# A change to a kernel

A Trainium2 kernel in Tile for eight cores. Each change is traced through the code before it is run; then its result is given, and at the end why.

## The reference

~~~python
import numpy as np
import jax
import jax.numpy as jnp
def _softmax(x, axis=-1):
    return jax.nn.softmax(x, axis=axis)
def _gelu(x):
    return jax.nn.gelu(x, approximate=True)
def _silu(x):
    return jax.nn.silu(x)
def _sigmoid(x):
    return jax.nn.sigmoid(x)
def _layernorm(x, axis=-1, eps=1e-5):
    m = jnp.mean(x, axis=axis, keepdims=True)
    v = jnp.var(x, axis=axis, keepdims=True)
    return (x - m) / jnp.sqrt(v + eps)
def _scatter_add(tgt, idx, src, axis=0):
    return tgt.at[idx].add(src)
def _segment_sum(src, seg, n):
    return jax.ops.segment_sum(src, seg, n)
kernel_name = 'mk_conv_seq_d1_conv_nhwc512_0f6552'
def setup_float32(seed: int = 0):
    np.random.seed(seed)
    _w = jnp.asarray
    def _rec_inputs():
        import jax
        import jax.numpy as jnp
        _gk = jax.random.key(0)
        x = -0.0001748 + 1 * jax.random.normal(jax.random.fold_in(_gk, 1), (16, 30, 30, 512), jnp.float32)
        return x
    x = _rec_inputs()
    def _L0_conv_setup():
        import jax, jax.numpy as jnp
        import numpy as np
        D_MODEL = 512
        NUM_HEADS = 8
        BIAS_SIZE = 2 * 30 - 1
        LN_EPS = 1e-05
        def _spatial_bias_matrix(spatial_bias, H, W):
            idx = jnp.arange(H * W)
            hh, ww = (idx // W, idx % W)
            dist = jnp.abs(hh[:, None] - hh[None, :]) + jnp.abs(ww[:, None] - ww[None, :])
            return spatial_bias[:, 0][dist]
        key = jax.random.key(0)
        ks = jax.random.split(key, 12)
        d = D_MODEL
        s = 1.0 / np.sqrt(d)
        inp = {'x': jax.random.normal(ks[0], (16, 30, 30, d), dtype=jnp.float32), 'wq': jax.random.normal(ks[1], (d, d), dtype=jnp.float32) * s, 'bq': jnp.zeros((d,), jnp.float32), 'wk': jax.random.normal(ks[2], (d, d), dtype=jnp.float32) * s, 'bk': jnp.zeros((d,), jnp.float32), 'wv': jax.random.normal(ks[3], (d, d), dtype=jnp.float32) * s, 'bv': jnp.zeros((d,), jnp.float32), 'wo': jax.random.normal(ks[4], (d, d), dtype=jnp.float32) * s, 'bo': jnp.zeros((d,), jnp.float32), 'ln_gamma': jnp.ones((d,), jnp.float32), 'ln_beta': jnp.zeros((d,), jnp.float32), 'spatial_bias': jax.random.normal(ks[5], (BIAS_SIZE, BIAS_SIZE), dtype=jnp.float32) * 0.02}
        return inp
    _L0_conv_all = _L0_conv_setup()
    _L0_conv_in = {k: v for k, v in _L0_conv_all.items() if k in ('wq', 'bq', 'wk', 'bk', 'wv', 'bv', 'wo', 'bo', 'ln_gamma', 'ln_beta', 'spatial_bias', )}
    del _L0_conv_all
    return {
        "x": x,
        "L0_conv_wq": _L0_conv_in["wq"],
        "L0_conv_bq": _L0_conv_in["bq"],
        "L0_conv_wk": _L0_conv_in["wk"],
        "L0_conv_bk": _L0_conv_in["bk"],
        "L0_conv_wv": _L0_conv_in["wv"],
        "L0_conv_bv": _L0_conv_in["bv"],
        "L0_conv_wo": _L0_conv_in["wo"],
        "L0_conv_bo": _L0_conv_in["bo"],
        "L0_conv_ln_gamma": _L0_conv_in["ln_gamma"],
        "L0_conv_ln_beta": _L0_conv_in["ln_beta"],
        "L0_conv_spatial_bias": _L0_conv_in["spatial_bias"],
    }
def reference_float32(x, L0_conv_wq, L0_conv_bq, L0_conv_wk, L0_conv_bk, L0_conv_wv, L0_conv_bv, L0_conv_wo, L0_conv_bo, L0_conv_ln_gamma, L0_conv_ln_beta, L0_conv_spatial_bias):
    import jax
    import jax.numpy as jnp
    def _L0_conv_ref(x, wq, bq, wk, bk, wv, bv, wo, bo, ln_gamma, ln_beta, spatial_bias):
        import jax, jax.numpy as jnp
        import numpy as np
        D_MODEL = 512
        NUM_HEADS = 8
        BIAS_SIZE = 2 * 30 - 1
        LN_EPS = 1e-05
        def _spatial_bias_matrix(spatial_bias, H, W):
            idx = jnp.arange(H * W)
            hh, ww = (idx // W, idx % W)
            dist = jnp.abs(hh[:, None] - hh[None, :]) + jnp.abs(ww[:, None] - ww[None, :])
            return spatial_bias[:, 0][dist]
        B, H, W, d_model = x.shape
        S = H * W
        d_k = d_model // NUM_HEADS
        x_seq = x.reshape(B, S, d_model)
        def proj(w, b):
            return (x_seq @ w + b).reshape(B, S, NUM_HEADS, d_k).transpose(0, 2, 1, 3)
        q = proj(wq, bq)
        k = proj(wk, bk)
        v = proj(wv, bv)
        scores = jnp.einsum('bhqd,bhkd->bhqk', q, k) / jnp.sqrt(jnp.float32(d_k))
        scores = scores + _spatial_bias_matrix(spatial_bias, H, W)[None, None]
        attn = jax.nn.softmax(scores, axis=-1)
        ctx = jnp.einsum('bhqk,bhkd->bhqd', attn, v)
        ctx = ctx.transpose(0, 2, 1, 3).reshape(B, S, d_model)
        out = ctx @ wo + bo
        resid = out + x_seq
        mu = jnp.mean(resid, axis=-1, keepdims=True)
        var = jnp.mean((resid - mu) ** 2, axis=-1, keepdims=True)
        out = (resid - mu) * jax.lax.rsqrt(var + LN_EPS) * ln_gamma + ln_beta
        return out.reshape(B, H, W, d_model)
    def _gn(v, G=32, eps=1e-5):
        B_, H_, W_, C_ = v.shape
        g = v.reshape(B_, H_, W_, G, C_ // G)
        m = jnp.mean(g, axis=(1, 2, 4), keepdims=True)
        s = jnp.var(g, axis=(1, 2, 4), keepdims=True)
        return ((g - m) / jnp.sqrt(s + eps)).reshape(v.shape)
    def _ln_c(v, eps=1e-6):
        m = jnp.mean(v, axis=-1, keepdims=True)
        s = jnp.var(v, axis=-1, keepdims=True)
        return (v - m) / jnp.sqrt(s + eps)
    def _ln_t(v, eps=1e-5):
        m = jnp.mean(v, axis=-1, keepdims=True)
        s = jnp.var(v, axis=-1, keepdims=True)
        return (v - m) / jnp.sqrt(s + eps)
    def _to_tokens(v):
        B_, H_, W_, C_ = v.shape
        return v.reshape(B_, H_ * W_, C_)
    def _from_tokens(t, like):
        return t.reshape(like.shape)
    x = _L0_conv_ref(x, L0_conv_wq, L0_conv_bq, L0_conv_wk, L0_conv_bk, L0_conv_wv, L0_conv_bv, L0_conv_wo, L0_conv_bo, L0_conv_ln_gamma, L0_conv_ln_beta, L0_conv_spatial_bias)
    return x
_drawn_inputs = setup_float32
def setup_float32(seed=0):
    import zlib
    import numpy as np
    out = dict(_drawn_inputs(seed))
    spreads = {'L0_conv_bq': (0.0, 0.8),
     'L0_conv_bk': (0.0, 2.0),
     'L0_conv_bv': (0.0, 0.1),
     'L0_conv_bo': (0.0, 0.1),
     'L0_conv_ln_gamma': (1.0, 0.2),
     'L0_conv_ln_beta': (0.0, 0.1)}
    factors = {'L0_conv_spatial_bias': 39.002}
    for name, (base, spread) in spreads.items():
        noise = np.random.default_rng([zlib.crc32(name.encode()), seed]).standard_normal(out[name].shape)
        drawn = base * np.exp(spread * noise) if base else spread * noise
        out[name] = jnp.asarray(drawn.astype(out[name].dtype))
    for name, factor in factors.items():
        out[name] = (out[name] * factor).astype(out[name].dtype)
    return out
def setup_inputs():
    return {k: jnp.asarray(v).astype(jnp.bfloat16) for k, v in setup_float32(0).items()}
def reference(**inputs):
    out = reference_float32(**{k: v.astype(jnp.float32) for k, v in inputs.items()})
    return jax.tree.map(lambda v: v.astype(jnp.bfloat16), out)
~~~

## The kernel

This version passes the check below.

~~~python
import numpy as np
import concourse.bass as bass
import concourse.masks as masks
from concourse import mybir
from concourse.libnrt import ArmIdentity, get_dma_mask_from_physical
ACT = mybir.ActivationFunctionType
OP = mybir.AluOpType
BF = mybir.dt.bfloat16
F32 = mybir.dt.float32
EPS = 1e-5
NTOK, D, NKT, G = 900, 512, 7, 30
CN = 450
QT = [(0, 128), (128, 128), (256, 128), (384, 66)]
def input_shard_spec():
    return {"x": (("core_a", "core_b", "hbm"), None, None, None)}
def _rank_table():
    arms = [ArmIdentity(k, n=128) for k in range(128)]
    return {a.logical: a for a in arms}
def kernel(tc, ins, outs):
    nc = tc.nc
    x = ins["x"][:].rearrange("b h w d -> (b h w) d")
    out = outs[0][:].rearrange("b h w d -> (b h w) d")
    W = {n: ins[f"L0_conv_w{n}"] for n in "qkvo"}
    B = {n: ins[f"L0_conv_b{n}"] for n in "qkvo"}
    sbias = ins["L0_conv_spatial_bias"]
    by_rank = _rank_table()
    PE, DVE, ACTE, POOL, SP = nc.tensor, nc.vector, nc.scalar, nc.gpsimd, nc.sync
    import contextlib
    with contextlib.ExitStack() as es:
        cst = es.enter_context(tc.tile_pool(name="cst", bufs=1))
        ppool = es.enter_context(tc.tile_pool(name="pp", bufs=24))
        wk2 = es.enter_context(tc.tile_pool(name="wk2", bufs=2))
        wk3 = es.enter_context(tc.tile_pool(name="wk3", bufs=3))
        ps_sc = es.enter_context(tc.tile_pool(name="ps_sc", bufs=2, space=bass.MemoryType.PSUM))
        ps_av = es.enter_context(tc.tile_pool(name="ps_av", bufs=2, space=bass.MemoryType.PSUM))
        ps_m = es.enter_context(tc.tile_pool(name="ps_m", bufs=2, space=bass.MemoryType.PSUM))
        dr = es.enter_context(tc.tile_pool(name="dr", bufs=1, space=bass.MemoryType.DRAM))
        land = dr.tile([8, 2 * NTOK, D], BF, name="land", addr_space="Local")
        HT = dr.tile([G, 59 * G], BF, name="HT", addr_space="Local")
        xn = [cst.tile([128, 8, D], BF, name=f"xn{b}") for b in range(2)]
        wt = {n: cst.tile([128, 4, D], BF, name=f"w{n}") for n in "qkvo"}
        z = cst.tile([G, G], BF, name="z")
        ACTE.dma_start(out=z[:], in_=bass.AP(sbias, 0, [[59, G], [59, G]]))
        def load_x(b, eng):
            for c in range(2):
                for qt, (q0, p) in enumerate(QT):
                    r0 = b * NTOK + c * CN + q0
                    eng.dma_start(out=xn[b][:p, c * 4 + qt, :], in_=x[r0:r0 + p, :])
        load_x(0, SP)
        for n in "qkv":
            ACTE.dma_start(out=wt[n][:], in_=W[n][:, :].rearrange("(t p) o -> p t o", p=128))
        bqk = {}
        for n in "qk":
            raw = cst.tile([128, 4], BF, name=f"b{n}r")
            POOL.dma_start(out=raw[:], in_=B[n][:].rearrange("(t p) -> p t", p=128))
            bqk[n] = cst.tile([128, 4], F32, name=f"b{n}f")
            DVE.tensor_copy(bqk[n][:], raw[:])
        bc = {}
        def bcast(name, src):
            t = cst.tile([128, D], BF, name=name)
            POOL.dma_start(out=t[:], in_=bass.AP(src, 0, [[0, 128], [1, D]]))
            bc[name] = t
        bcast("bv", B["v"])
        ident = cst.tile([128, 128], BF, name="ident")
        masks.make_identity(nc, ident[:])
        pm = np.zeros((G, 59), np.float32)
        for a in range(59):
            pm[abs(a - 29), a] = 1
        perm = cst.tile([G, 59], BF, name="perm")
        POOL.dma_start(out=perm[:], in_=nc.inline_tensor(pm, name="permc")[:, :])
        zp = ps_m.tile([59, G], F32, name="m")
        PE.matmul(zp[:], perm[:], z[:], start=True, stop=True)
        r = cst.tile([59, 59], BF, name="rtab")
        DVE.tensor_copy(r[:, 29:59], zp[:])
        DVE.tensor_copy(bass.AP(r[:].tensor, r[:].offset + 28, [list(r[:].ap[0]), [-1, 29]]), zp[:, 1:30])
        hm = cst.tile([59, G, G], BF, name="hm")
        DVE.tensor_copy(hm[:], bass.AP(r[:].tensor, r[:].offset + 29, [list(r[:].ap[0]), [-1, G], [1, G]]))
        hta = HT[:]
        ACTE.dma_start(out=bass.AP(hta.tensor, hta.offset, [[G, 59], [59 * G, G], [1, G]]), in_=hm[:])
        E = cst.tile([128, NKT, NTOK], BF, name="E")
        EL = cst.tile([32, NTOK], BF, name="EL")
        def load_E(t, eng):
            k, end = t * 128, t * 128 + 128
            while k < end:
                kh, kw = divmod(k, G)
                n = min(G - kw, end - k)
                eng.dma_start(
                    out=E[k - t * 128:k - t * 128 + n, t, :],
                    in_=bass.AP(hta.tensor, hta.offset + kw * 59 * G + (29 - kh) * G, [[59 * G, n], [1, NTOK]]))
                k += n
        for t in range(NKT):
            load_E(t, ACTE if t < 2 else SP)
        for h in range(8):
            SP.dma_start(out=EL[4 * h:4 * h + 4, :],
                         in_=bass.AP(hta.tensor, hta.offset + 26 * 59 * G, [[59 * G, 4], [1, NTOK]]))
        SP.dma_start(out=wt["o"][:], in_=W["o"][:, :].rearrange("(t p) o -> p t o", p=128))
        load_x(1, SP)
        bcast("bo", B["o"])
        bcast("ga", ins["L0_conv_ln_gamma"])
        bcast("be", ins["L0_conv_ln_beta"])
        mk = np.zeros((32, 8), np.float32)
        for h in range(8):
            mk[4 * h:4 * h + 4, h] = 1
        mask = cst.tile([32, 8], F32, name="mask")
        POOL.dma_start(out=mask[:], in_=nc.inline_tensor(mk, name="hmask")[:, :])
        neghalf = cst.tile([128, 1], F32, name="neghalf")
        POOL.memset(neghalf[:], -0.5)
        xT = [cst.tile([128, 4, NTOK], BF, name=f"xT{b}") for b in range(2)]
        QTt = [[cst.tile([128, NTOK], BF, name=f"Q{b}{j}") for j in range(4)] for b in range(2)]
        KTt = [[cst.tile([128, NTOK], BF, name=f"K{b}{j}") for j in range(4)] for b in range(2)]
        V = [cst.tile([128, NKT, 8, 66], BF, name=f"V{b}") for b in range(2)]
        VL = [cst.tile([128, 8, 66], BF, name=f"VL{b}") for b in range(2)]
        KL = [cst.tile([128, 4, 128], BF, name=f"KL{b}") for b in range(2)]
        PL = [cst.tile([128, CN], BF, name=f"PL{c}") for c in range(2)]
        R = cst.tile([128, 16, 8], F32, name="R")
        for b in range(2):
            POOL.memset(KL[b][:], 0.0)
            POOL.memset(VL[b][:], 0.0)
            POOL.memset(V[b][:, :, :, 64:65], 1.0)
            POOL.memset(PL[b][:], 0.0)
        POOL.memset(R[:], 1.0)
        def t_x(b, i):
            c, qt = divmod(i, 4)
            q0, p = QT[qt]
            ps = ps_m.tile([128, 4, 128], BF, name="m")
            for d in range(4):
                PE.transpose(ps[:, d, :p], xn[b][:p, i, 128 * d:128 * d + 128], ident[:p, :p])
            DVE.tensor_copy(xT[b][:, :, c * CN + q0:c * CN + q0 + p], ps[:, :, :p])
            POOL.tensor_tensor(xn[b][:p, i, :], xn[b][:p, i, :], bc["bo"][:p, :], OP.add)
        def proj(b, n, j, h):
            dst = (QTt if n == "q" else KTt)[b][j]
            ps = ps_m.tile([128, 512], F32, name="m")
            for d in range(4):
                PE.matmul(ps[:, :CN], wt[n][:, d, 128 * j:128 * j + 128], xT[b][:, d, h * CN:h * CN + CN],
                          start=d == 0, stop=d == 3)
            o = dst[:, h * CN:h * CN + CN]
            if n == "q":
                ACTE.activation(o, ps[:, :CN], ACT.Identity, bias=bqk[n][:, j:j + 1])
            else:
                DVE.tensor_scalar(o, ps[:, :CN], bqk[n][:, j:j + 1], None, OP.add)
                if h == 1:
                    for e in range(2):
                        POOL.tensor_copy(KL[b][64 * e:64 * e + 64, j, 8 * j + 4 * e:8 * j + 4 * e + 4],
                                         dst[64 * e:64 * e + 64, 896:900])
        bvv = bc["bv"][:].rearrange("p (h d) -> p h d", h=8)
        def vproj(b, t):
            ps = ps_m.tile([128, 512], F32, name="m")
            for d in range(4):
                PE.matmul(ps[:], xT[b][:, d, 128 * t:128 * t + 128], wt["v"][:, d, :], start=d == 0, stop=d == 3)
            DVE.tensor_tensor(V[b][:, t, :, 0:64], ps[:].rearrange("p (h d) -> p h d", h=8), bvv, OP.add)
        def vleft(b):
            xl = wk2.tile([128, 4, 32, 4], BF, name="xl")
            POOL.tensor_copy(xl[:], xT[b][:, :, 896:900].unsqueeze(2).to_broadcast([128, 4, 32, 4]))
            ps = ps_m.tile([128, 512], F32, name="m")
            for d in range(4):
                PE.matmul(ps[:], xl[:, d, :, :].rearrange("p a b -> p (a b)"), wt["v"][:, d, :], start=d == 0, stop=d == 3)
            tmp = wk2.tile([32, 8, 64], F32, name="vltmp")
            DVE.tensor_tensor(tmp[:], ps[0:32, :].rearrange("p (h d) -> p h d", h=8), bvv[0:32], OP.add)
            DVE.tensor_tensor(VL[b][0:32, :, 0:64], tmp[:], mask[:].unsqueeze(2).to_broadcast([32, 8, 64]), OP.mult)
            DVE.tensor_copy(VL[b][0:32, :, 64:65], mask[:].unsqueeze(2))
        def sleft(b, c):
            ps = ps_m.tile([128, 512], F32, name="m")
            for j in range(4):
                PE.matmul(ps[:, :CN], KL[b][:, j, :], QTt[b][j][:, c * CN:c * CN + CN], start=j == 0, stop=j == 3)
            p = PL[c]
            ACTE.activation(p[0:32, :], ps[0:32, :CN], ACT.Exp, scale=0.125)
            DVE.tensor_tensor(p[0:32, :], p[0:32, :], EL[:, c * CN:c * CN + CN], OP.mult)
        P = {}
        def score(u, kt):
            b, c, j = u
            ps = ps_sc.tile([128, 2, 512], F32, name="sc")
            for h in range(2):
                PE.matmul(ps[:, h, :CN], KTt[b][j][64 * h:64 * h + 64, 128 * kt:128 * kt + 128],
                          QTt[b][j][64 * h:64 * h + 64, c * CN:c * CN + CN], start=True, stop=True)
            p = ppool.tile([128, 2, CN], BF, name="P")
            P[u, kt] = p
            ACTE.activation(p[:], ps[:, :, :CN], ACT.Exp, scale=0.125)
            eng = POOL if kt in (2, 5) else DVE
            eng.tensor_tensor(p[:], p[:], E[:, kt, c * CN:c * CN + CN].unsqueeze(1).to_broadcast([128, 2, CN]), OP.mult)
        ctx = {}
        ctxT = {}
        uidx = {}
        def av(u, half):
            b, c, j = u
            if half == 0:
                ctx[u] = wk2.tile([128, 4, 128], BF, name="ctx")
            ps = ps_av.tile([128, 2, 2, 65], F32, name="av")
            for qi in range(2):
                q0, m = QT[2 * half + qi]
                PE.matmul(ps[:m, qi, :, :], PL[c][:, q0:q0 + m], VL[b][:, 2 * j:2 * j + 2, 0:65],
                          start=qi == 0, stop=False, skip_group_check=True)
            for qi in range(2):
                q0, m = QT[2 * half + qi]
                for h in range(2):
                    for kt in range(NKT):
                        PE.matmul(ps[:m, qi, h, :], P[u, kt][:, h, q0:q0 + m], V[b][:, kt, 2 * j + h, 0:65],
                                  start=False, stop=kt == NKT - 1, skip_group_check=True)
            ui = (b * 2 + c) * 4 + j
            rr = R[:, ui, 4 * half:4 * half + 4].rearrange("p (a h) -> p a h", a=2)
            groups = [(0, 2, 128)] if half == 0 else [(0, 1, 128), (1, 2, 66)]
            for a0, a1, m in groups:
                DVE.reciprocal(rr[:m, a0:a1, :], ps[:m, a0:a1, :, 64])
                DVE.tensor_tensor(
                    ctx[u][:m, 2 * half + a0:2 * half + a1, :].rearrange("p a (h d) -> p a h d", h=2),
                    ps[:m, a0:a1, :, 0:64],
                    rr[:m, a0:a1, :].unsqueeze(3).to_broadcast([m, a1 - a0, 2, 64]), OP.mult)
        def ctr(u):
            b, c, j = u
            if (b, c) not in ctxT:
                ctxT[b, c] = wk2.tile([128, 4, CN], BF, name="ctxT")
            ps = ps_m.tile([128, 512], BF, name="m")
            for qt, (q0, m) in enumerate(QT):
                PE.transpose(ps[:, q0:q0 + m], ctx[u][:m, qt, :], ident[:m, :m])
            DVE.tensor_copy(ctxT[b, c][:, j, :], ps[:, :CN])
        O = {}
        def oproj(b, c, qt):
            q0, m = QT[qt]
            if qt == 0:
                O[b, c] = (wk2.tile([128, 3, D], BF, name="o3"), wk2.tile([128, D], BF, name="o1"))
            ps = ps_m.tile([128, 512], F32, name="m")
            for j in range(4):
                PE.matmul(ps[:m, :], ctxT[b, c][:, j, q0:q0 + m], wt["o"][:, j, :], start=j == 0, stop=j == 3)
            rt = wk3.tile([128, D], F32, name="rt")
            DVE.tensor_tensor(rt[:m, :], ps[:m, :], xn[b][:m, c * 4 + qt, :], OP.add)
            st = wk3.tile([128, 6], F32, name="st")
            DVE.bn_stats(st[:m, :], rt[:m, :])
            mv = wk3.tile([128, 2], F32, name="mv")
            DVE.bn_aggr(mv[:m, :], st[:m, :])
            rs = wk3.tile([128, 1], F32, name="rs")
            POOL.tensor_scalar(rs[:m, :], mv[:m, 1:2], EPS, None, OP.add)
            POOL.tensor_tensor(rs[:m, :], rs[:m, :], neghalf[:m, :], OP.pow)
            yt = wk3.tile([128, D], BF, name="yt")
            DVE.tensor_scalar(yt[:m, :], rt[:m, :], mv[:m, 0:1], rs[:m, :], OP.subtract, OP.mult)
            o = O[b, c][0][:m, qt, :] if qt < 3 else O[b, c][1][:m, :]
            POOL.tensor_tensor(yt[:m, :], yt[:m, :], bc["ga"][:m, :], OP.mult)
            POOL.tensor_tensor(o, yt[:m, :], bc["be"][:m, :], OP.add)
        def send(cc, b, c):
            i = b * 2 + c
            o3, o1 = O[b, c]
            r0 = b * NTOK + c * CN
            for arm in tc.SwitchCoreId([mybir.EngineType.Pool, mybir.EngineType.SP], n=128):
                rank = arm.logical % 8
                base = arm.logical - rank
                if rank == 0:
                    if i == 0:
                        cc.wait_entry_barrier(synchronizes=[land[:]])
                    SP.dma_start(out=out[r0:r0 + 384, :].rearrange("(t p) d -> p t d", p=128), in_=o3[:])
                    SP.dma_start(out=out[r0 + 384:r0 + CN, :], in_=o1[:66, :])
                    cnt = sum(2 * get_dma_mask_from_physical(by_rank[base + k].pa.phys, arm.pa.phys).bit_count()
                              for k in range(1, 8))
                    cc.wait_inc(cc.sems[i], cnt, acquire=[land[:]])
                    for k in range(1, 8):
                        s0 = k * 2 * NTOK + r0
                        SP.dma_start(out=out[s0:s0 + CN, :], in_=land[k, r0:r0 + CN, :])
                else:
                    dst = by_rank[base].pa
                    kw = dict(remote_sem=cc.sems[i], pid=dst.pnc, routing_id=dst.rid,
                              dma_engine_mask=get_dma_mask_from_physical(arm.pa.phys, dst.phys))
                    cc.remote_dma(land[rank, r0:r0 + 384, :].rearrange("(t p) d -> p t d", p=128), o3[:], **kw)
                    cc.remote_dma(land[rank, r0 + 384:r0 + CN, :], o1[:66, :], **kw)
        units = [(b, c, j) for b in range(2) for c in range(2) for j in range(4)]
        kts = [(u, k) for u in units for k in range(NKT)]
        bursts = [kts[i:i + 2] for i in range(0, len(kts), 2)]
        unit_end = {u: (7 * i + 6) // 2 for i, u in enumerate(units)}
        unit_start = {u: (7 * i) // 2 for i, u in enumerate(units)}
        with tc.collective(replica_groups=[list(range(8))], shared_outs=[land[:]], sems=4) as cc:
            for t in range(NKT):
                pass
            with tc.manual_schedule(engines={mybir.EngineType.PE}):
                for i in range(8):
                    t_x(0, i)
                for h in range(2):
                    proj(0, "q", 0, h)
                    proj(0, "k", 0, h)
                for t in range(NKT):
                    ACTE.activation(E[:, t, :], E[:, t, :], ACT.Exp)
                ACTE.activation(EL[:], EL[:], ACT.Exp)
                F = []
                def add(dl, early, cost, fn, *a):
                    F.append((dl, early, cost, fn, a))
                def qk(b, j, dl, early):
                    for h in range(2):
                        add(dl, early, 0.95, proj, b, "k", j, h)
                    for h in range(2):
                        add(dl, early, 0.95, proj, b, "q", j, h)
                def after(u, lag):
                    return unit_end[u] + lag
                for j in range(1, 4):
                    qk(0, j, unit_start[(0, 0, j)] - 1, 0)
                for t in range(NKT):
                    add(unit_end[(0, 0, 1)], 0, 1.08, vproj, 0, t)
                add(unit_end[(0, 0, 1)], 0, 1.08, vleft, 0)
                for i in range(8):
                    add(unit_start[(0, 1, 2)], unit_start[(0, 0, 2)], 0.27, t_x, 1, i)
                for j in range(4):
                    qk(1, j, unit_start[(1, 0, j)] - 1, 0)
                for t in range(NKT):
                    add(unit_end[(1, 0, 1)], 0, 1.08, vproj, 1, t)
                add(unit_end[(1, 0, 1)], 0, 1.08, vleft, 1)
                for b in range(2):
                    for c in range(2):
                        add(unit_end[(b, c, 0)] + (7 if c == 0 else 2), unit_start[(b, c, 0)], 0.95, sleft, b, c)
                for u in units:
                    b, c, j = u
                    lag = 8 if (c == 0 and j == 0) else 7
                    dl = unit_end[u] + lag
                    add(dl, unit_end[u] + 1, 1.1, av, u, 0)
                    add(dl + 0.1, unit_end[u] + 1, 1.1, av, u, 1)
                    add(dl + 1.2, unit_end[u] + 2, 0.27, ctr, u)
                    if j == 3:
                        for qt in range(4):
                            add(dl + 4 + 3 * qt, unit_end[u] + 3, 1.08, oproj, b, c, qt)
                        add(dl + 4 + 9.5, unit_end[u] + 4, 0.0, send, cc, b, c)
                F.sort(key=lambda f: f[0])
                total = sum(f[2] for f in F)
                nb = len(bursts)
                done = 0.0
                for i, bu in enumerate(bursts):
                    for u, k in bu:
                        score(u, k)
                    target = total * (i + 1) / nb
                    while F:
                        forced = F[0][0] <= i
                        cand = next((f for f in F if f[1] <= i), None)
                        if forced:
                            f = F[0]
                        elif cand is not None and done < target and cand[0] < 10 ** 6:
                            f = cand
                        else:
                            break
                        F.remove(f)
                        done += f[2]
                        f[3](*f[4])
                for f in F:
                    f[3](*f[4])
~~~

## The check

Each version is built for the chip and then run in the instruction-level simulator with its race detector on. The run must end, and the outputs must be finite and agree with the reference within bounds. A version can fail by a data race, a semaphore race, a deadlock, NaN or inf, wrong values, a read of memory that it has not written, or a refusal by the build. The simulator fills memory that was never written with NaN and refuses most reads of bytes that still belong to an earlier tile. Tile gives a tile its slot at its first write; tiles of one tag take their slots in the order in which the code first writes them, while other ready work may be reordered; a deadlock over slots is found when the kernel is built.

## Change 1, to the kernel above

~~~diff
--- before.py
+++ after.py
@@ -32,8 +32,7 @@
         wk2 = es.enter_context(tc.tile_pool(name="wk2", bufs=2))
         wk3 = es.enter_context(tc.tile_pool(name="wk3", bufs=3))
         ps_sc = es.enter_context(tc.tile_pool(name="ps_sc", bufs=2, space=bass.MemoryType.PSUM))
-        ps_av = es.enter_context(tc.tile_pool(name="ps_av", bufs=2, space=bass.MemoryType.PSUM))
-        ps_m = es.enter_context(tc.tile_pool(name="ps_m", bufs=2, space=bass.MemoryType.PSUM))
+        ps_m = es.enter_context(tc.tile_pool(name="ps_m", bufs=4, space=bass.MemoryType.PSUM))
         dr = es.enter_context(tc.tile_pool(name="dr", bufs=1, space=bass.MemoryType.DRAM))
         land = dr.tile([8, 2 * NTOK, D], BF, name="land", addr_space="Local")
         HT = dr.tile([G, 59 * G], BF, name="HT", addr_space="Local")
@@ -43,68 +42,74 @@
         ACTE.dma_start(out=z[:], in_=bass.AP(sbias, 0, [[59, G], [59, G]]))
         def load_x(b, eng):
             for c in range(2):
-                for qt, (q0, p) in enumerate(QT):
-                    r0 = b * NTOK + c * CN + q0
-                    eng.dma_start(out=xn[b][:p, c * 4 + qt, :], in_=x[r0:r0 + p, :])
+                r0 = b * NTOK + c * CN
+                eng.dma_start(out=xn[b][:, c * 4:c * 4 + 3, :],
+                              in_=x[r0:r0 + 384, :].rearrange("(t p) d -> p t d", p=128))
+                eng.dma_start(out=xn[b][:66, c * 4 + 3, :], in_=x[r0 + 384:r0 + CN, :])
         load_x(0, SP)
-        for n in "qkv":
-            ACTE.dma_start(out=wt[n][:], in_=W[n][:, :].rearrange("(t p) o -> p t o", p=128))
+        def load_w(n, eng):
+            eng.dma_start(out=wt[n][:], in_=W[n][:, :].rearrange("(t p) o -> p t o", p=128))
+        load_w("q", ACTE)
+        load_w("k", ACTE)
+        load_w("v", SP)
+        warm = cst.tile([128, 512], BF, name="warm")
+        DVE.memset(warm[:], 0.0)
+        ident = cst.tile([128, 128], BF, name="ident")
+        masks.make_identity(nc, ident[:])
         bqk = {}
         for n in "qk":
             raw = cst.tile([128, 4], BF, name=f"b{n}r")
             POOL.dma_start(out=raw[:], in_=B[n][:].rearrange("(t p) -> p t", p=128))
             bqk[n] = cst.tile([128, 4], F32, name=f"b{n}f")
             DVE.tensor_copy(bqk[n][:], raw[:])
+        perm = cst.tile([G, 59], BF, name="perm")
+        POOL.memset(perm[:], 0.0)
+        for sgn in (1, -1):
+            POOL.affine_select(out=perm[:], in_=perm[:], compare_op=OP.not_equal, fill=1.0,
+                               base=-29 * sgn, pattern=[[sgn, 59]], channel_multiplier=-1)
         bc = {}
-        def bcast(name, src):
+        def bcast(name, src, eng):
             t = cst.tile([128, D], BF, name=name)
-            POOL.dma_start(out=t[:], in_=bass.AP(src, 0, [[0, 128], [1, D]]))
+            eng.dma_start(out=t[:], in_=bass.AP(src, 0, [[0, 128], [1, D]]))
             bc[name] = t
-        bcast("bv", B["v"])
-        ident = cst.tile([128, 128], BF, name="ident")
-        masks.make_identity(nc, ident[:])
-        pm = np.zeros((G, 59), np.float32)
-        for a in range(59):
-            pm[abs(a - 29), a] = 1
-        perm = cst.tile([G, 59], BF, name="perm")
-        POOL.dma_start(out=perm[:], in_=nc.inline_tensor(pm, name="permc")[:, :])
-        zp = ps_m.tile([59, G], F32, name="m")
-        PE.matmul(zp[:], perm[:], z[:], start=True, stop=True)
-        r = cst.tile([59, 59], BF, name="rtab")
-        DVE.tensor_copy(r[:, 29:59], zp[:])
-        DVE.tensor_copy(bass.AP(r[:].tensor, r[:].offset + 28, [list(r[:].ap[0]), [-1, 29]]), zp[:, 1:30])
-        hm = cst.tile([59, G, G], BF, name="hm")
-        DVE.tensor_copy(hm[:], bass.AP(r[:].tensor, r[:].offset + 29, [list(r[:].ap[0]), [-1, G], [1, G]]))
-        hta = HT[:]
-        ACTE.dma_start(out=bass.AP(hta.tensor, hta.offset, [[G, 59], [59 * G, G], [1, G]]), in_=hm[:])
+        bcast("bv", B["v"], POOL)
+        mask = cst.tile([32, 8], F32, name="mask")
+        POOL.memset(mask[:], 1.0)
+        POOL.affine_select(out=mask[:], in_=mask[:], compare_op=OP.is_ge, fill=0.0,
+                           base=0, pattern=[[-4, 8]], channel_multiplier=1)
+        POOL.affine_select(out=mask[:], in_=mask[:], compare_op=OP.is_ge, fill=0.0,
+                           base=3, pattern=[[4, 8]], channel_multiplier=-1)
+        neghalf = cst.tile([128, 1], F32, name="neghalf")
+        POOL.memset(neghalf[:], -0.5)
         E = cst.tile([128, NKT, NTOK], BF, name="E")
         EL = cst.tile([32, NTOK], BF, name="EL")
-        def load_E(t, eng):
-            k, end = t * 128, t * 128 + 128
-            while k < end:
-                kh, kw = divmod(k, G)
-                n = min(G - kw, end - k)
-                eng.dma_start(
-                    out=E[k - t * 128:k - t * 128 + n, t, :],
-                    in_=bass.AP(hta.tensor, hta.offset + kw * 59 * G + (29 - kh) * G, [[59 * G, n], [1, NTOK]]))
-                k += n
-        for t in range(NKT):
-            load_E(t, ACTE if t < 2 else SP)
-        for h in range(8):
-            SP.dma_start(out=EL[4 * h:4 * h + 4, :],
-                         in_=bass.AP(hta.tensor, hta.offset + 26 * 59 * G, [[59 * G, 4], [1, NTOK]]))
-        SP.dma_start(out=wt["o"][:], in_=W["o"][:, :].rearrange("(t p) o -> p t o", p=128))
-        load_x(1, SP)
-        bcast("bo", B["o"])
-        bcast("ga", ins["L0_conv_ln_gamma"])
-        bcast("be", ins["L0_conv_ln_beta"])
-        mk = np.zeros((32, 8), np.float32)
-        for h in range(8):
-            mk[4 * h:4 * h + 4, h] = 1
-        mask = cst.tile([32, 8], F32, name="mask")
-        POOL.dma_start(out=mask[:], in_=nc.inline_tensor(mk, name="hmask")[:, :])
-        neghalf = cst.tile([128, 1], F32, name="neghalf")
-        POOL.memset(neghalf[:], -0.5)
+        hta = HT[:]
+        def bias_table():
+            zp = ps_m.tile([59, G], F32, name="m")
+            PE.matmul(zp[:], perm[:], z[:], start=True, stop=True)
+            r = cst.tile([59, 59], BF, name="rtab")
+            ACTE.activation(r[:, 29:59], zp[:], ACT.Exp)
+            DVE.tensor_copy(bass.AP(r[:].tensor, r[:].offset + 28, [list(r[:].ap[0]), [-1, 29]]), r[:, 30:59])
+            hm = cst.tile([59, G, G], BF, name="hm")
+            DVE.tensor_copy(hm[:], bass.AP(r[:].tensor, r[:].offset + 29, [list(r[:].ap[0]), [-1, G], [1, G]]))
+            SP.dma_start(out=bass.AP(hta.tensor, hta.offset, [[G, 59], [59 * G, G], [1, G]]), in_=hm[:])
+            for t in range(NKT):
+                k, end = t * 128, t * 128 + 128
+                while k < end:
+                    kh, kw = divmod(k, G)
+                    n = min(G - kw, end - k)
+                    SP.dma_start(
+                        out=E[k - t * 128:k - t * 128 + n, t, :],
+                        in_=bass.AP(hta.tensor, hta.offset + kw * 59 * G + (29 - kh) * G, [[59 * G, n], [1, NTOK]]))
+                    k += n
+            for h in range(8):
+                SP.dma_start(out=EL[4 * h:4 * h + 4, :],
+                             in_=bass.AP(hta.tensor, hta.offset + 26 * 59 * G, [[59 * G, 4], [1, NTOK]]))
+            load_x(1, SP)
+            bcast("bo", B["o"], SP)
+            load_w("o", SP)
+            bcast("ga", ins["L0_conv_ln_gamma"], SP)
+            bcast("be", ins["L0_conv_ln_beta"], SP)
         xT = [cst.tile([128, 4, NTOK], BF, name=f"xT{b}") for b in range(2)]
         QTt = [[cst.tile([128, NTOK], BF, name=f"Q{b}{j}") for j in range(4)] for b in range(2)]
         KTt = [[cst.tile([128, NTOK], BF, name=f"K{b}{j}") for j in range(4)] for b in range(2)]
@@ -125,8 +130,15 @@
             ps = ps_m.tile([128, 4, 128], BF, name="m")
             for d in range(4):
                 PE.transpose(ps[:, d, :p], xn[b][:p, i, 128 * d:128 * d + 128], ident[:p, :p])
-            DVE.tensor_copy(xT[b][:, :, c * CN + q0:c * CN + q0 + p], ps[:, :, :p])
-            POOL.tensor_tensor(xn[b][:p, i, :], xn[b][:p, i, :], bc["bo"][:p, :], OP.add)
+            o = xT[b][:, :, c * CN + q0:c * CN + q0 + p]
+            if b == 0 and i % 2:
+                ACTE.copy(o, ps[:, :, :p])
+            else:
+                DVE.tensor_copy(o, ps[:, :, :p])
+        def add_bo(b):
+            for i in range(8):
+                p = QT[i % 4][1]
+                POOL.tensor_tensor(xn[b][:p, i, :], xn[b][:p, i, :], bc["bo"][:p, :], OP.add)
         def proj(b, n, j, h):
             dst = (QTt if n == "q" else KTt)[b][j]
             ps = ps_m.tile([128, 512], F32, name="m")
@@ -134,14 +146,14 @@
                 PE.matmul(ps[:, :CN], wt[n][:, d, 128 * j:128 * j + 128], xT[b][:, d, h * CN:h * CN + CN],
                           start=d == 0, stop=d == 3)
             o = dst[:, h * CN:h * CN + CN]
-            if n == "q":
+            if n == "q" or b + j > 0:
                 ACTE.activation(o, ps[:, :CN], ACT.Identity, bias=bqk[n][:, j:j + 1])
             else:
                 DVE.tensor_scalar(o, ps[:, :CN], bqk[n][:, j:j + 1], None, OP.add)
-                if h == 1:
-                    for e in range(2):
-                        POOL.tensor_copy(KL[b][64 * e:64 * e + 64, j, 8 * j + 4 * e:8 * j + 4 * e + 4],
-                                         dst[64 * e:64 * e + 64, 896:900])
+            if n == "k" and h == 1:
+                for e in range(2):
+                    POOL.tensor_copy(KL[b][64 * e:64 * e + 64, j, 8 * j + 4 * e:8 * j + 4 * e + 4],
+                                     dst[64 * e:64 * e + 64, 896:900])
         bvv = bc["bv"][:].rearrange("p (h d) -> p h d", h=8)
         def vproj(b, t):
             ps = ps_m.tile([128, 512], F32, name="m")
@@ -184,7 +196,8 @@
             b, c, j = u
             if half == 0:
                 ctx[u] = wk2.tile([128, 4, 128], BF, name="ctx")
-            ps = ps_av.tile([128, 2, 2, 65], F32, name="av")
+            pst = ps_m.tile([128, 512], F32, name="m")
+            ps = pst[:, 0:260].rearrange("p (a h d) -> p a h d", a=2, h=2)
             for qi in range(2):
                 q0, m = QT[2 * half + qi]
                 PE.matmul(ps[:m, qi, :, :], PL[c][:, q0:q0 + m], VL[b][:, 2 * j:2 * j + 2, 0:65],
@@ -216,7 +229,7 @@
         def oproj(b, c, qt):
             q0, m = QT[qt]
             if qt == 0:
-                O[b, c] = (wk2.tile([128, 3, D], BF, name="o3"), wk2.tile([128, D], BF, name="o1"))
+                O[b, c] = cst.tile([128, 4, D], BF, name=f"o{b}{c}")
             ps = ps_m.tile([128, 512], F32, name="m")
             for j in range(4):
                 PE.matmul(ps[:m, :], ctxT[b, c][:, j, q0:q0 + m], wt["o"][:, j, :], start=j == 0, stop=j == 3)
@@ -226,55 +239,66 @@
             DVE.bn_stats(st[:m, :], rt[:m, :])
             mv = wk3.tile([128, 2], F32, name="mv")
             DVE.bn_aggr(mv[:m, :], st[:m, :])
-            rs = wk3.tile([128, 1], F32, name="rs")
-            POOL.tensor_scalar(rs[:m, :], mv[:m, 1:2], EPS, None, OP.add)
-            POOL.tensor_tensor(rs[:m, :], rs[:m, :], neghalf[:m, :], OP.pow)
+            rs = wk3.tile([128, 2], F32, name="rs")
+            POOL.tensor_scalar(rs[:m, 0:1], mv[:m, 1:2], EPS, None, OP.add)
+            POOL.tensor_tensor(rs[:m, 0:1], rs[:m, 0:1], neghalf[:m, :], OP.pow)
+            DVE.scalar_tensor_tensor(rs[:m, 1:2], mv[:m, 0:1], -1.0, rs[:m, 0:1], OP.mult, OP.mult)
             yt = wk3.tile([128, D], BF, name="yt")
-            DVE.tensor_scalar(yt[:m, :], rt[:m, :], mv[:m, 0:1], rs[:m, :], OP.subtract, OP.mult)
-            o = O[b, c][0][:m, qt, :] if qt < 3 else O[b, c][1][:m, :]
-            POOL.tensor_tensor(yt[:m, :], yt[:m, :], bc["ga"][:m, :], OP.mult)
-            POOL.tensor_tensor(o, yt[:m, :], bc["be"][:m, :], OP.add)
-        def send(cc, b, c):
-            i = b * 2 + c
-            o3, o1 = O[b, c]
-            r0 = b * NTOK + c * CN
+            ACTE.activation(yt[:m, :], rt[:m, :], ACT.Identity, bias=rs[:m, 1:2], scale=rs[:m, 0:1])
+            DVE.tensor_tensor(yt[:m, :], yt[:m, :], bc["ga"][:m, :], OP.mult)
+            DVE.tensor_tensor(O[b, c][:m, qt, :], yt[:m, :], bc["be"][:m, :], OP.add)
+        PIECES = [(0, 0, 0, 4), (0, 1, 0, 4), (1, 0, 0, 4), (1, 1, 0, 2), (1, 1, 2, 4)]
+        outk = out.rearrange("(k r) d -> k r d", k=8)
+        def send(cc, i):
+            b, c, t0, t1 = PIECES[i]
+            o = O[b, c]
+            r0 = b * NTOK + c * CN + QT[t0][0]
+            full = t1 if t1 < 4 else 3
+            nf = (full - t0) * 128
+            n = nf + (66 if t1 == 4 else 0)
             for arm in tc.SwitchCoreId([mybir.EngineType.Pool, mybir.EngineType.SP], n=128):
                 rank = arm.logical % 8
                 base = arm.logical - rank
                 if rank == 0:
                     if i == 0:
                         cc.wait_entry_barrier(synchronizes=[land[:]])
-                    SP.dma_start(out=out[r0:r0 + 384, :].rearrange("(t p) d -> p t d", p=128), in_=o3[:])
-                    SP.dma_start(out=out[r0 + 384:r0 + CN, :], in_=o1[:66, :])
-                    cnt = sum(2 * get_dma_mask_from_physical(by_rank[base + k].pa.phys, arm.pa.phys).bit_count()
+                    SP.dma_start(out=out[r0:r0 + nf, :].rearrange("(t p) d -> p t d", p=128), in_=o[:, t0:full, :])
+                    if t1 == 4:
+                        SP.dma_start(out=out[r0 + nf:r0 + n, :], in_=o[:66, 3, :])
+                    cnt = sum((1 + (t1 == 4)) *
+                              get_dma_mask_from_physical(by_rank[base + k].pa.phys, arm.pa.phys).bit_count()
                               for k in range(1, 8))
                     cc.wait_inc(cc.sems[i], cnt, acquire=[land[:]])
-                    for k in range(1, 8):
-                        s0 = k * 2 * NTOK + r0
-                        SP.dma_start(out=out[s0:s0 + CN, :], in_=land[k, r0:r0 + CN, :])
+                    SP.dma_start(out=outk[1:8, r0:r0 + n, :], in_=land[1:8, r0:r0 + n, :])
                 else:
                     dst = by_rank[base].pa
                     kw = dict(remote_sem=cc.sems[i], pid=dst.pnc, routing_id=dst.rid,
                               dma_engine_mask=get_dma_mask_from_physical(arm.pa.phys, dst.phys))
-                    cc.remote_dma(land[rank, r0:r0 + 384, :].rearrange("(t p) d -> p t d", p=128), o3[:], **kw)
-                    cc.remote_dma(land[rank, r0 + 384:r0 + CN, :], o1[:66, :], **kw)
+                    cc.remote_dma(land[rank, r0:r0 + nf, :].rearrange("(t p) d -> p t d", p=128), o[:, t0:full, :], **kw)
+                    if t1 == 4:
+                        cc.remote_dma(land[rank, r0 + nf:r0 + n, :], o[:66, 3, :], **kw)
         units = [(b, c, j) for b in range(2) for c in range(2) for j in range(4)]
         kts = [(u, k) for u in units for k in range(NKT)]
         bursts = [kts[i:i + 2] for i in range(0, len(kts), 2)]
         unit_end = {u: (7 * i + 6) // 2 for i, u in enumerate(units)}
         unit_start = {u: (7 * i) // 2 for i, u in enumerate(units)}
-        with tc.collective(replica_groups=[list(range(8))], shared_outs=[land[:]], sems=4) as cc:
-            for t in range(NKT):
-                pass
+        with tc.collective(replica_groups=[list(range(8))], shared_outs=[land[:]], sems=5) as cc:
             with tc.manual_schedule(engines={mybir.EngineType.PE}):
+                wp = ps_m.tile([128, 512], F32, name="m")
                 for i in range(8):
+                    PE.matmul(wp[:], warm[:, 0:128], warm[:], start=True, stop=True)
+                for i in range(4):
+                    t_x(0, i)
+                bias_table()
+                for i in range(4, 8):
                     t_x(0, i)
                 for h in range(2):
-                    proj(0, "q", 0, h)
                     proj(0, "k", 0, h)
-                for t in range(NKT):
-                    ACTE.activation(E[:, t, :], E[:, t, :], ACT.Exp)
-                ACTE.activation(EL[:], EL[:], ACT.Exp)
+                    if h == 0:
+                        proj(0, "q", 0, h)
+                proj(0, "q", 0, 1)
+                add_bo(0)
+                add_bo(1)
                 F = []
                 def add(dl, early, cost, fn, *a):
                     F.append((dl, early, cost, fn, a))
@@ -310,7 +334,9 @@
                     if j == 3:
                         for qt in range(4):
                             add(dl + 4 + 3 * qt, unit_end[u] + 3, 1.08, oproj, b, c, qt)
-                        add(dl + 4 + 9.5, unit_end[u] + 4, 0.0, send, cc, b, c)
+                        for i, (pb, pc, t0, t1) in enumerate(PIECES):
+                            if (pb, pc) == (b, c):
+                                add(dl + 4 + 3 * t1 - 2.5, unit_end[u] + 4, 0.0, send, cc, i)
                 F.sort(key=lambda f: f[0])
                 total = sum(f[2] for f in F)
                 nb = len(bursts)
~~~

### Trace

1. Hunks in order.
 - Pools: `ps_av` goes, and `ps_m` rises from 2 to 4 slots.
 - `load_x`: two DMAs per half in place of four; `load_w` is split over ACT and SP.
 - New `warm`; `ident` moves up. `perm` and `mask` are now made by `affine_select`, and the old `pm` and `mk` loads go.
 - `bias_table()` takes in the bias matmul, exp, HT, the E and EL loads, `load_x(1, SP)`, and the bo, wo, ga and be loads.
 - `t_x`: alternate evictions go to ACT and its bo add is removed. New `add_bo`.
 - `proj`: most K evictions go to ACT, and the KL copy moves out of the branch.
 - `av` takes an "m" slot.
 - `oproj`: output tiles in `cst`, normalisation on ACT, gamma and beta on DVE.
 - `send`: five pieces, five semaphores, one landing copy.
 - Prologue: warm matmuls, a new order, `add_bo(0)`, `add_bo(1)`. The E exps are removed.

2. PSUM. `sc` is [128,2,512] F32, 4 KiB, two banks, times 2 slots = 4 banks. "m" is at most 2 KiB, one bank, times 4 = 4 banks. The sum is 8 of 8.

3. SBUF, in bytes per partition.
 - xn 16384, weights 16384, bc 4096, hm 1800, E 12600, EL 1800: 53064.
 - xT, Q and K 14400 each: 96264.
 - V 14784, VL 2112, KL 2048, PL 1800, R 512: 117520.
 - P 24 x 1800 = 43200: 160720.
 - wk2: xl 2048, vltmp 4096, ctx 2048, ctxT 7200: 176112.
 - wk3: rt 6144, yt 3072: 185328.
 - New o tiles 4 x 4096 and warm 1024: 202736.
 - Small tiles add under 2 KiB. The usable space is about 208 KiB, so it fits.

4. Does `perm` come out the same? For sgn=1 the expression is a - p - 29, zero at a = 29 + p. For sgn=-1 it is 29 - a - p, zero at a = 29 - p. With `not_equal` keeping the input and 1.0 filling elsewhere, ones stand at |a - 29| = p: p=0 gives column 29, p=29 gives columns 0 and 58. This equals the removed `pm`. For `mask`, p - 4h >= 0 and 3 + 4h - p >= 0 leave rows 4h..4h+3, as in the removed loop.

5. Is the exp of the bias applied exactly once? `ACTE.activation(r[:, 29:59], zp[:], ACT.Exp)` writes columns 29..58. The DVE copy reads 30..58 and writes 28 down to 0, without overlap. HT therefore holds exp(bias), and E and EL load it. The later in-place exps are gone, so once. `score` and `sleft` come after `bias_table()` in program order, so E and EL have writers first.

6. "m" slots and the manual PE order. `wp` takes eight complete matmuls and has no reader, so its release needs only those. Each later "m" tile is filled and then evicted by DVE or ACT. `av` fills one bank, starting with `start=qi == 0` at m=128, which clears the written bits on all four quadrants. The qi=1 matmul uses other columns and finds clear bits. The view is 260 F32 = 1040 bytes, inside its bank. No tile waits for a later "m" tile.

7. `proj`. The K eviction on ACT uses an F32 [128,1] bias, as Q does. The KL copy still reads `dst[..., 896:900]` after h=1. Prologue order K0, Q0, K1, Q1 is complete before the first `score`.

8. `oproj`. `scalar_tensor_tensor` forms (mean * -1) * rs in column 1. ACT then gives rt * rs - mean * rs, the same normalisation. All operands are in SBUF or legal for their engine, F32 scalars, starting at partition 0.

9. `send`. The pieces of (1,1): t 0..2 gives nf = n = 256. t 2..4 starts at 256 with full = 3, nf = 128, n = 194, ending at 450. Each remote rank issues 1 + (t1 == 4) DMAs, and `cnt` uses that factor, so the semaphore total agrees. Piece 3 has deadline dl + 7.5 after `oproj` qt=1 at dl + 7; piece 4 is at dl + 13.5 after qt=3 at dl + 13. Its `early` is also later, so a send cannot overtake. `outk` has 14400 / 8 = 1800 rows per k, matching `land`. The unwritten part of o (row 66 up, t=3) is not read.

10. The moved bo add. Before, `t_x` ran `PE.transpose(ps..., xn[b]...)` and only then `POOL.tensor_tensor(xn..., bc["bo"], OP.add)`, so xT held plain x and xn afterwards held x + bo for the residual. Does `add_bo` keep that order for both batches?
 - b=0: `t_x(0, 0..7)` all come before `add_bo(0)` in the code. The pool write follows the transposes as a write after read. Correct.
 - b=1: `add_bo(1)` follows at once in the prologue. The transposes are queued later: `add(unit_start[(0, 1, 2)], unit_start[(0, 0, 2)], 0.27, t_x, 1, i)`. unit_start[(0,0,2)] = 7 and unit_start[(0,1,2)] = 21, so `t_x(1, 0)` is traced at burst 7 at the earliest, after `add_bo(1)`.
 Tile then orders the transpose as a read after the pool write. xT[1] holds x + bo.

11. Effect of step 10. Nothing subtracts bo again. Q, K and V of batch 1 are each shifted by bo @ w. bo has spread 0.1 and each weight has scale 1/sqrt(512), so each shift has spread about 0.1 per feature. The softmax weights sum to one, so the V shift passes whole into ctx, and through wo it adds a constant vector of spread about 0.1 to every token. The residual is near 1 in spread; the layernorm removes only the mean over features. The outputs of batch 1 are off by about 0.1 typically and 0.3 at the worst features, on every core. That is far above bf16 rounding (about 0.004 near 1). It is ordered and finite, so neither race nor NaN.

12. Other names: `bc["bo"]`, `bc["ga"]`, `bc["be"]`, `wt["o"]` and xn[1] are all loaded in `bias_table()`, before their readers. `bc["bv"]` is set before `bvv`.

13. Weighing. Space, banks, slots, semaphore counts and the exp rework close. The one fault is `add_bo(1)` ahead of every `t_x(1, i)`, certain on every schedule. Its only doubt is the width of the bounds, which are not printed. Forecast: the build and the run end, and the second batch of each core comes out finite but wrong.

Verdict before the run: it gives wrong values (chance of passing: 7 in 100).

### Result

The version gave wrong values.

~~~text
AssertionError: relative error 6.966198e-02 > 2e-2
assert 0.06966198143473545 < 0.02
~~~

## Trying a fix

Step 10 found it: `add_bo(1)` precedes every `t_x(1, i)`. Step 11's shift of about 0.1 in half the rows gives 0.1/sqrt(2), about 0.07 overall, matching 0.06966 against 2e-2. The add must follow those transposes and precede `oproj(1, ...)`, so it is queued between them.

~~~diff
--- before.py
+++ after.py
@@ -299,5 +299,4 @@
                 proj(0, "q", 0, 1)
                 add_bo(0)
-                add_bo(1)
                 F = []
                 def add(dl, early, cost, fn, *a):
@@ -317,4 +316,5 @@
                 for i in range(8):
                     add(unit_start[(0, 1, 2)], unit_start[(0, 0, 2)], 0.27, t_x, 1, i)
+                add(unit_start[(0, 1, 2)] + 0.1, unit_start[(0, 1, 2)], 0.0, add_bo, 1)
                 for j in range(4):
                     qk(1, j, unit_start[(1, 0, j)] - 1, 0)
~~~

The eight `t_x(1, i)` have deadline 21 and sort before the new entry at 21.1, so all are traced first. `oproj(1, ...)` cannot start before burst 44, so its residual includes bo. No tile, DMA or count is added. The Pool adds wait only on transposes already traced. The 0.07 error is fully accounted for, leaving only a small chance of a second, hidden error. Chance of passing: 94 in 100.

The patched version passed the check.

The run confirms that queueing the batch 1 add behind its transposes cures the fault; it was not run on a chip. Only the early placement of those adds is given up. The reading "about 0.07 overall" guesses that the unprinted formula is a root-mean-square ratio. "The Pool adds wait only on transposes already traced" is false: they also need `bc["bo"]`, which an SP DMA fills.

## Why change 1 failed

The deciding rule is program order, from the code: Tile makes a read wait for a write that the code issues earlier. In the starting kernel `t_x` did the add itself, after its own transposes, so xT held plain x.

The change issued `add_bo(1)` in the prologue, so each `t_x(1, i)` read x + bo into xT[1]. The residual was still right, because xn is meant to hold x + bo there. A chip would compute the same wrong values, since the order is an enforced dependency (not run).

The trace in hindsight. The forecast was right. Step 10 decided it, with the bursts 7 and 21 recounted correctly, and step 11 carried the shift through V and `wo`. Of the three shifts it names, that of K adds the same score to every key of a query and cancels in the softmax. The doubt left in step 13, the width of the bounds, is settled by the message. The patched version keeps the space total, the 8 banks and the piece counts of steps 2, 3 and 9, and it passes.

To carry over. When an in-place update is hoisted out of the function that also read the old value, check for each buffer that every reader of the old value is still issued before the update, including readers queued for later. For conflicting accesses to one tile, dependency tracking keeps whatever order the code writes.
